# A change to a kernel

A Trainium2 kernel in raw Bass. Each change is traced through the code before it is run; then its result is given, and at the end why.

## The inputs

From the reference program:

~~~python
kernel_name = 'mk_seq_postln_d2_jaxref_r8_f47f8d'
~~~

The reference program's inputs, by name, type and shape:

~~~text
L0_attn_x: float32 [4, 512, 256]
L0_attn_q_a_w: float32 [256, 192]
L0_attn_q_a_ln_w: float32 [192]
L0_attn_q_b_w: float32 [192, 3072]
L0_attn_kv_a_w: float32 [256, 128]
L0_attn_kv_a_ln_w: float32 [64]
L0_attn_kv_b_w: float32 [64, 4096]
L0_attn_o_w: float32 [2048, 256]
L0_ffn_gate_w: int32 [1024, 256]
L0_ffn_gate_scale: float32 [1024]
L0_ffn_up_w: int32 [1024, 256]
L0_ffn_up_scale: float32 [1024]
L0_ffn_down_w: int32 [256, 1024]
L0_ffn_down_scale: float32 [256]
L1_attn_w_qkv: float32 [256, 768]
L1_attn_w_out: float32 [256, 256]
L1_ffn_up_kernel: float32 [256, 1024]
L1_ffn_up_bias: float32 [1024]
L1_ffn_down_kernel: float32 [1024, 256]
L1_ffn_down_bias: float32 [256]
~~~

## The kernel

This version passes the check below. Parts that the changes do not touch are left out, as marked.

~~~python
from contextlib import ExitStack
import numpy as np
import concourse.bass as bass
from concourse import mybir
F32 = mybir.dt.float32
BF16 = mybir.dt.bfloat16
F32R = mybir.dt.float32r
I32 = mybir.dt.int32
U32 = mybir.dt.uint32
ALU = mybir.AluOpType
ACT = mybir.ActivationFunctionType
AX = mybir.AxisListType
P = 128
ARENA = 22176
B, T, D = 4, 512, 256
TT = T // P
KD = D // P
H = 16
NP = H // 2
NOPE, ROPE, VH, LAT, QL = 128, 64, 128, 64, 192
QH = NOPE + ROPE
QA = QL + LAT + ROPE
SCALE0 = QH ** -0.5
RMS_EPS, LN_EPS = 1e-6, 1e-5
I = 1024
# ... lines 26 to 105 left out
class Mla(Heads):
    def __init__(self, sem, stage):
# ... lines 108 to 113 left out
        self.rms_ready = sem(stage + "_rms_ready")
        self.pro = sem(stage + "_pro")
        self.lat_ready = sem(stage + "_lat_ready")
        self.lat_T = sem(stage + "_lat_T")
# ... lines 118 to 123 stand in the diff
        self.nope_B = sem(stage + "_nope_B")
        self.rot_chain = sem(stage + "_rot_chain")
        self.rope_A = sem(stage + "_rope_A")
        self.rope_B = sem(stage + "_rope_B")
# ... lines 128 to 162 left out
class Chain:
    def __init__(self, engine, sem, base=0):
        self.engine, self.sem, self.base, self.n = engine, sem, base, 0
    def did(self, instruction):
        instruction.then_inc(self.sem, 1)
        self.n += 1
    def wait(self):
        self.engine.wait_ge(self.sem, self.base + self.n)
def build(nc, w, cos_tok, sin_tok, cos_rows, sin_rows, out):
    ctx = ExitStack()
    with ctx:
        def sb(name, shape, dt=F32):
            return ctx.enter_context(nc.sbuf_tensor(name, shape, dt))
        def sem(name):
            return ctx.enter_context(nc.semaphore(name))
        x_tok = sb("x_tok", [P, B * TT, D])
        x_s = sb("x_s", [P, TT, D])
        xT = sb("xT", [P, KD, T])
        ident = sb("ident", [P, P])
# ... lines 182 to 211 left out
        arena = sb("arena", [P, ARENA])
        def view(at, dims, dt=F32):
            words = int(np.prod(dims)) // (2 if dt == BF16 else 1)
            assert at + words <= ARENA, (at, dims)
            v = arena[:, at:at + words]
            if dt != F32:
                v = v.bitcast(dt)
            if len(dims) == 1:
                return v
            names = "abcd"[:len(dims)]
            return v.rearrange(f"p ({' '.join(names)}) -> p {' '.join(names)}", **dict(zip(names, dims)))
        ctx_tok = view(0, [TT, H * LAT])
        ctxT = view(4096, [NP, T])
        weff = view(8192, [NP, 2, 2, P])
        wvo = view(12288, [NP, D])
        wst = view(14336, [2, 2, P])
        wqa = view(14848, [KD, QA])
        ctab = view(15488, [TT, ROPE])
        stab = view(15744, [TT, ROPE])
        crow = view(16000, [T])
# ... lines 232 to 238 stand in the diff
        sq = view(21126, [TT, D])
        lnq = view(22150, [2])
        lnkv = view(22152, [1])
        ssq = view(22154, [2, TT])
        lnr = view(22162, [2, TT])
        rms = sb("rms", [P, 2, TT])
# ... lines 245 to 249 left out
        wqT = view(4096, [4, QL])
        wkvT = view(4864, [2, 4, LAT])
# ... lines 252 to 255 left out
        qst = view(0, [H, T], BF16)
        kst = view(4096, [H, T], BF16)
        parts = view(8192, [4, 3, T], BF16)
        left = view(11264, [2, T])
# ... lines 260 to 262 left out
        rec = view(18432, [TT, H])
        rec_kept = view(18496, [TT, H])
        ctx1T = view(18560, [KD, T])
        recT = view(19584, [T])
# ... lines 267 to 272 stand in the diff
            if i == 0:
                return pT01[:, m, :].rearrange("p (j t) -> p j t", j=3)
            return pT23[:, m, 0:i + 2, (i - 1) * P:i * P]
        wg_made, wu_made, wd_made = view(0, [KD, I]), view(2048, [KD, I]), view(4096, [KI, D])
        wu, wg, wd = view(8192, [KD, I]), view(10240, [KD, I]), view(17024, [KI, D])
        hT = view(0, [KI, T])
        gate = view(4096, [2, T])
        def probs_of(hh, q):
            return probs[hh][:, sum(PROBS[:q]):sum(PROBS[:q + 1])]
        bank = [ctx.enter_context(nc.psum_tensor(f"bank{i}", [P, 512], F32)) for i in range(8)]
        scores_bank, pT_bank, fold_bank, n_bank, ctx_bank = bank[0:3], bank[3:5], bank[5], bank[6], bank[7]
        qa_bank, ctxT_bank, lat_bank = (bank[2], bank[5], bank[6], bank[0]), (bank[3], bank[4], bank[1], bank[7]), \
# ... lines 285 to 287 left out
        scratch = nc.dram_tensor("qk_parts", [B, 4, P // HD, HD, 3, T], BF16, kind="Internal").ap()
# ... lines 289 to 291 left out
        st = [None, Mla(sem, "mla"), Ffn0(sem, "ffn0"), Mha(sem, "mha"), Ffn1(sem, "ffn1")]
# ... lines 293 to 296 left out
        def _(sp):
# ... lines 298 to 300 left out
            def load_heads(i):
                heads, ow = ((g.heads0_loaded, g.ow0_loaded), (g.heads1_loaded, g.ow1_loaded))[i % 2]
                sp.dma_start(qb0s[i % 2], q_b[0:P, i, :, :]).then_inc(heads, 16)
                sp.dma_start(qb1s[i % 2][0:QL - P], q_b[P:QL, i, :, :]).then_inc(heads, 16)
                sp.dma_start(kvbs[i % 2][0:LAT], kv_b[:, i, :, :]).then_inc(heads, 16)
                sp.dma_start(owbs[i % 2], o_w[:, i, :, :]).then_inc(ow, 16)
            for to, src in ((lnq[:, 0:1], w["L0_attn_q_a_ln_w"][0:P]),
                            (lnq[0:QL - P, 1:2], w["L0_attn_q_a_ln_w"][P:QL]),
                            (lnkv[0:LAT], w["L0_attn_kv_a_ln_w"])):
                sp.dma_start(to, src.rearrange("(p a) -> p a", a=1)).then_inc(g.norms_loaded, 16)
# ... lines 311 to 318 left out
                sp.wait_ge(g.folded, 2 * i - 2)
                sp.wait_ge(g.fold_a, 5 * i - 6)
                load_heads(i)
# ... lines 322 to 343 stand in the diff
                sp.dma_start(x_s[:], x_tok[:, 0:TT, :]).then_inc(st[s].xs_loaded, 16)
                with sp.Fori(1, B) as b:
# ... lines 346 to 352 stand in the diff
            sp.wait_ge(st[1].pv_done, H * B)
            sp.dma_start(wd, int_weights[2]).then_inc(g.ffn_loaded, 16)
            xs_loads(2)
# ... lines 356 to 361 left out
            def store_parts(b):
                sp.wait_ge(s3.cut, 12 * b + 12)
                sp.dma_start(scratch[bass.ds(b, 1)].rearrange("o m h d c t -> (h d) (o m) c t"), parts)\
                  .then_inc(s3.scratch_stored, 16)
            with sp.Fori(1, B) as b:
                sp.wait_ge(s3.xs_T, 2 * b)
                sp.wait_ge(st[2].ln_done, TT * b + TT + 1)
                sp.dma_start(x_s[:], x_tok[:, bass.ds(TT * b, TT), :]).then_inc(s3.xs_loaded, 16)
                store_parts(b - 1)
            store_parts(B - 1)
            def load_stack(b, half):
                for blk in range(NBLK):
                    for to, m, part in ((qst, half, PARTS_Q[blk]), (kst, 2 + half, PARTS_K[blk])):
                        sp.dma_start(to[blk * HD:(blk + 1) * HD, half * 8:half * 8 + 8, :],
                                     scratch[bass.ds(b, 1), m, :, :, part, :]
# ... lines 377 to 380 left out
            with sp.Fori(1, B) as b:
# ... lines 382 to 385 left out
            with sp.Fori(0, B) as b:
                sp.wait_ge(st[4].ln_done, TT * b + TT + 1)
                sp.dma_start(x_out[:, bass.ds(TT * b, TT), :], x_tok[:, bass.ds(TT * b, TT), :])\
# ... lines 389 to 391 left out
        def _(pool):
            def stage_values(n, hh, first=False):
                z = st[3]
                head = 2 * n + hh
                if not first:
                    pool.wait_ge(z.pv_done, head - 1)
                    pool.tensor_copy(vst[hh][:, :, :, bass.ds((head + 6) % 8 * HD, HD)],
                                     zeros[:, 0:2 * TT * HD].rearrange("p (a b c) -> p a b c", a=2, b=TT)).then_inc(z.v_cleared, 1)
                values = v_tok[:, bass.ds(n // NP * TT, TT), bass.ds(head % H * HD, HD)]
                hi, lo = (vst[hh][:, m, :, bass.ds(head % 8 * HD, HD)] for m in range(2))
                pool.tensor_copy(hi, values).then_inc(z.v_hi, 1)
                pool.wait_ge(z.v_hi, head + 1)
                pool.tensor_tensor(lo, values, hi.bitcast(F32), ALU.subtract).then_inc(z.v_staged, 1)
            pool.dma_start(wqa[:, :, 0:QL], w["L0_attn_q_a_w"].rearrange("(k p) n -> p k n", p=P))\
                .then_inc(g.qa_loaded, 16)
            pool.dma_start(wqa[:, :, QL:QA], w["L0_attn_kv_a_w"].rearrange("(k p) n -> p k n", p=P))\
                .then_inc(g.qa_loaded, 16)
            pool.memset(ident[:], 0.0).then_inc(g.primed, 1)
# ... lines 410 to 421 left out
            for m in (ident, ident_bf):
# ... lines 423 to 429 left out
            for to, name in ((gsc, "L0_ffn_gate_scale"), (usc, "L0_ffn_up_scale"), (dsc, "L0_ffn_down_scale"),
                             (ubias, "L1_ffn_up_bias")):
                pool.dma_start(to[:], w[name].rearrange("(i p) -> p i", p=P),
                               allow_slow_non_contiguous=True).then_inc(g.scales_loaded, 16)
            pool.dma_start(dbias[:], w["L1_ffn_down_bias"].rearrange("(a n) -> a n", a=1).broadcast_to([P, D]))\
# ... lines 435 to 439 left out
            chain = Chain(pool, g.q_steps)
            for m in range(2):
                pool.wait_ge(g.q_ready, m + 1)
                for half in range(2):
                    mags = q_abs[:, m, half * 1024:half * 1024 + 1024]
                    blocks = mags.rearrange("p (n k) -> p n k", k=BS)
                    of = slice(half * 32, half * 32 + 32)
                    if m or half:
                        pool.wait_ge(g.w4_quantised, 2 * m + half)
                    chain.did(pool.tensor_tensor(blocks, blocks, q_inv[:, m, of].unsqueeze(2)
                                                 .broadcast_to([P, 32, BS]), ALU.mult))
                    for n, mid in enumerate(MIDS):
                        step = 0.5 if n < 4 else 1.0 if n < 6 else 2.0
                        chain.wait()
                        to = q_acc if n == 0 else q_cmp
                        chain.did(pool.tensor_scalar(to[:], mags, mid, step, ALU.is_ge, ALU.mult))
                        if n:
                            chain.wait()
                            chain.did(pool.tensor_tensor(q_acc[:], q_acc[:], q_cmp[:], ALU.add))
                    chain.wait()
                    pool.tensor_tensor(blocks, q_acc[:].rearrange("p (n k) -> p n k", k=BS),
                                       q_scale[:, m, of].unsqueeze(2).broadcast_to([P, 32, BS]), ALU.mult)\
# ... lines 462 to 464 left out
            for hh in range(2):
                pool.tensor_copy(vst[hh][:].rearrange("p a b c -> p (a b) c"),
                                 zeros[:].unsqueeze(1).broadcast_to([P, 2 * TT, P])).then_inc(z.v_cleared, 1)
# ... lines 468 to 471 left out
            with pool.Fori(1, B * NP) as n:
# ... lines 473 to 475 left out
        def _(pe):
            def transposed_x(b, s):
                pe.wait_ge(st[s].xs_loaded, 16 * b + 16)
                for k in range(KD):
                    for t in range(TT):
                        last = pe.transpose(bank[k][:, t * P:(t + 1) * P], x_s[:, t, k * P:(k + 1) * P], ident[:])
                    last.then_inc(st[s].xs_T, 1)
            def scores(s, n, hh, i, first):
# ... lines 484 to 489 left out
                for q in STEPS[i]:
                    to, wide = scores_bank[i], (q + 1) * P
                    o = QOFF[q]
                    if s == 1:
                        pe.matmul(to[:, o:o + wide], qT[:, hh, q * P:(q + 1) * P], kT[:, hh, 0:wide],
                                  start=True, stop=False)
                    else:
                        head = (n % NP) * 2 + hh
                        pe.matmul(to[:, o:o + wide],
                                  qst[:, bass.ds(head, 1), q * P:(q + 1) * P].rearrange("p a b -> p (a b)"),
                                  kst[:, bass.ds(head, 1), 0:wide].rearrange("p a b -> p (a b)"),
                                  start=True, stop=False)
                    last = pe.matmul(to[:, o + q * P:o + wide], ident_bf[:], mask_bf[:], start=False, stop=True)
                last.then_inc(z.scored, 1)
            def transpose_probs(s, n, hh, i):
                z = st[s]
                pe.wait_ge(z.exped, 8 * n + 4 * hh + (2, 3, 4)[i])
                to = pT_bank[(3 * hh + i) % 2] if s == 1 else pT_bank3[i]
                for q in STEPS[i]:
                    for j in range(q + 1):
                        o = QOFF[q] + j * P
                        last = pe.transpose(to[:, o:o + P], probs_of(hh, q)[:, j * P:(j + 1) * P], ident[:])
                last.then_inc(z.probs_T, 1)
            def contexts3(n, hh, tiles, half, stop=False):
                z = st[3]
                if tiles == 0:
                    pe.wait_ge(z.pT0_copied, 2 * n + hh + 1)
                    pe.wait_ge(z.v_staged, 2 * n + hh + 1)
                    products = ((0, 0, pT01[:, :, 0:2 * P]), (1, P, pT01[:, :, 2 * P:3 * P]))
                else:
                    pe.wait_ge(z.pT2_copied, 2 * n + hh + 1)
                    products = [(j, 2 * P, pT23[:, :, j, :]) for j in range(3)]
                    products.append((3, 3 * P, pT23[:, :, 3, P:2 * P]))
# ... lines 523 to 528 left out
            def contexts(s, n, hh, i):
# ... lines 530 to 533 left out
                wide = LAT + 1
                for q in STEPS[i]:
                    for j in range(q + 1):
                        last = pe.matmul(ctx_bank[:, q * wide:(q + 1) * wide],
                                         pT[i][:, QOFF[q] + j * P:QOFF[q] + (j + 1) * P],
# ... lines 539 to 555 stand in the diff
                if sums_of is not None:
                    pe.wait_ge(st[1].res_done, 2 * sums_of + 3)
                if not first and not second:
                    contexts(1, n - 1, hh, 2)
                for i in range(3):
                    if not first:
                        transpose_probs(1, *last, i)
                    if i == 2 and fold:
# ... lines 564 to 566 left out
                    if i == 2 and fold:
# ... lines 568 to 593 left out
                                         start=(k == 0), stop=(k == KD - 1))
                    last.then_inc(z.qa_out, 1)
            def fold_first(b):
                z = st[1]
# ... lines 598 to 609 stand in the diff
                n0 = NP * b
                head1(n0, 0, first=True, fold=True)
                head1(n0, 1, second=True, sums_of=None if first else b - 1)
                with pe.Fori(1, NP - 1) as p:
                    head1(n0 + p, 0, fold=True)
# ... lines 615 to 626 left out
            def transposed_contexts(b):
                z = st[1]
                pe.wait_ge(z.ctx_out, H * b + H + 1)
                for c in range(NP):
                    if c >= 4:
                        pe.wait_ge(z.ctxT_a, NP * b + c - 3)
                    for t in range(TT):
                        last = pe.transpose(ctxT_bank[c % 4][:, t * P:(t + 1) * P], ctx_tok[:, t, c * P:(c + 1) * P], ident[:])
# ... lines 635 to 644 left out
            def out_rec(b):
# ... lines 646 to 648 left out
                for t in range(TT):
                    last = pe.transpose(ctx_half[1][0:H, t * P:(t + 1) * P], rec_kept[:, t, :], ident[:])
# ... lines 651 to 670 left out
            def sequence3(b, first=False):
# ... lines 672 to 674 left out
                if first:
# ... lines 676 to 678 left out
                    with pe.Fori(1, 4) as p:
# ... lines 680 to 701 left out
                with pe.Fori(5, NP) as p:
# ... lines 703 to 718 left out
            def fold(i, buffer, loads):
                qb0, qb1, kvb, owb = qb0s[buffer], qb1s[buffer], kvbs[buffer], owbs[buffer]
                pe.wait_ge((g.heads0_loaded, g.heads1_loaded)[buffer], 48 * loads)
                for h in range(4):
                    if h == 3:
                        pe.wait_ge(g.kv_scaled, i + 1)
                    to = bank[h // 2][:, (h % 2) * QL:(h % 2 + 1) * QL]
                    pe.transpose(to[:, 0:P], qb0[:, h, 0:NOPE], ident[:])
                    last = pe.transpose(to[:, P:QL], qb1[0:QL - P, h, 0:NOPE], ident[0:QL - P, 0:QL - P])
                    if h % 2:
                        last.then_inc(g.fold_T, 1)
                for v in range(2):
                    for h in range(4):
                        o = (v * 4 + h) * LAT
                        last = pe.transpose(bank[2][:, o:o + LAT], kvb[0:LAT, h, v * P:(v + 1) * P],
                                            ident[0:LAT, 0:LAT])
# ... lines 735 to 737 left out
                for h in range(4):
                    pe.matmul(bank[3][:, h * LAT:(h + 1) * LAT], wqT[:, h, 0:P], wkvT[:, 0, h, :],
                              start=True, stop=True)
                for h in range(4):
                    last = pe.matmul(bank[4][0:LAT, h * LAT:(h + 1) * LAT], wqT[:, h, P:QL], wkvT[:, 0, h, :],
# ... lines 743 to 797 left out
            def ffn0(b, more):
# ... lines 799 to 801 left out
                for i in range(KI):
                    if i >= 2:
                        pe.wait_ge(z.h_ready, KI * b + i - 1)
                    for m, weights in enumerate((wg, wu)):
                        to = bank[2 + 2 * (i % 2) + m]
                        for k in range(KD):
                            last = pe.matmul(to[:, :], weights[:, k, i * P:(i + 1) * P], xT[:, k, :],
# ... lines 809 to 861 left out
            with pe.Fori(0, B - 1) as b:
# ... lines 863 to 884 left out
            with pe.Fori(0, B - 1) as b:
# ... lines 886 to 895 left out
            with pe.Fori(1, B) as b:
# ... lines 897 to 900 left out
            with pe.Fori(0, B - 1) as b:
# ... lines 902 to 912 left out
        def _(act):
            copy = lambda to, src, scale=1.0: act.activation(to, src, ACT.Copy, scale=scale)
# ... lines 915 to 924 left out
            def copy_hi(n, hh, i):
# ... lines 926 to 928 left out
                copy(pT_part(i, 0), pT_bank3[i][:, 0:wide].rearrange("p (j t) -> p j t", t=P)).then_inc(z.hi_copied, 1)
            def nope(n, hh):
                z = st[1]
# ... lines 932 to 937 stand in the diff
                    if fold and hh and i == 1:
# ... lines 939 to 944 stand in the diff
                if after_first:
                    after_first()
                head1(n0, 1, fold=True)
                with act.Fori(1, NP - 1) as p:
                    head1(n0 + p, 0, fold=True)
                    head1(n0 + p, 1, fold=True)
# ... lines 951 to 960 left out
            def rec_out(b):
                z = st[3]
                act.wait_ge(z.rec_T, b + 1)
                copy(recT[0:H, :], ctx_half[1][0:H, :]).then_inc(z.recT_copied, 1)
            def sequence3(b, first=False):
# ... lines 966 to 969 left out
                if first:
                    with act.Fori(1, 4) as p:
# ... lines 972 to 983 left out
                copy(ctx1T[:, 0, :], ctx_half[0][:, :]).then_inc(z.ctxT_a, 1)
                with act.Fori(5, NP) as p:
                    head3(n0 + p, 0)
                    head3(n0 + p, 1)
            def copy_in(s, b):
                act.wait_ge(st[s].xs_T, 2 * b + 1)
                copy(xT[:, 0, :], bank[0][:, :]).then_inc(st[s].xT_a, 1)
# ... lines 991 to 997 left out
            def fold(i, buffer, loads):
                act.wait_ge((g.heads0_loaded, g.heads1_loaded)[buffer], 48 * loads)
                for k, src in enumerate((qb0s[buffer], qb1s[buffer])):
                    rows = P if k == 0 else QL - P
                    for hh in range(2):
                        act.activation(
                            weff[0:rows, bass.ds(2 * i, 2), k, 1, (1 - hh) * ROPE:(2 - hh) * ROPE],
                            src[0:rows, hh::2, NOPE:QH], ACT.Copy, scale=lnq_s[0:rows, k:k + 1])\
                            .then_inc(g.fold_a, 1)
                act.wait_ge(g.fold_T, 3 * i + 2)
                copy(wqT[:, 2:4, :].rearrange("p a b -> p (a b)"), bank[1][:, 0:2 * QL]).then_inc(g.fold_T_a, 1)
                act.wait_ge(g.folded, 2 * i + 2)
                copy(wvo[:, bass.ds(2 * i, 2), :].rearrange("p a b -> p (a b)"), bank[5][:, :]).then_inc(g.fold_a, 1)
            with act.Fori(0, 2) as twice:
                for buffer in range(2):
                    fold(2 * twice + buffer, buffer, twice + 1)
            for n in range(1, 20, 2):
                act.wait_ge(g.prep_T, n + 1)
                copy(prep_to[n], bank[n % 8][:, :]).then_inc(g.prep_a, 1)
            z = st[1]
            act.wait_ge(g.consts_ready, 7)
            def enter(b):
                copy_in(1, b)
                for t in (2, 3):
                    act.wait_ge(z.qa_out, TT * b + t + 1)
                    copy(qkv[:, t, :], qa_bank[t][:, 0:QA]).then_inc(z.qa_a, 1)
            def rsqrt_means(b):
                for c, width in enumerate((QL, LAT)):
                    act.wait_ge(z.sums_ready, 2 * b + c + 1)
                    act.activation(lnr[:, c, :], ssq[:, c, :], ACT.Ln, bias=eps_rms[:, 0:1], scale=1.0 / width)\
                        .then_inc(z.rms_chain, 1)
# ... lines 1029 to 1043 stand in the diff
            pairs1(0)
            with act.Fori(1, B) as b:
                enter(b)
                copy_contexts(b - 1, range(0, 2))
# ... lines 1048 to 1061 left out
            with act.Fori(0, B - 1) as b:
# ... lines 1063 to 1068 left out
            with act.Fori(0, B) as b:
                copy_in(3, b)
                act.wait_ge(z.scratch_stored, 16 * b + 1)
                for m in range(4):
                    act.wait_ge(z.qk_out, 4 * b + m + 1)
                    copy(parts[:, m, 0, :], bank[2 + m][:, :], scale=HD ** -0.5 if m < 2 else 1.0)\
                        .then_inc(z.first_cut, 1)
                act.wait_ge(z.v_out, b + 1)
                for half in range(2):
                    copy(v_tok[:, bass.ds(TT * b + 2 * half, 2), :],
                         bank[6 + half][:, :].rearrange("p (t d) -> p t d", t=2)).then_inc(z.v_copied, 1)
            for n in range(1, 8, 2):
                act.wait_ge(g.w4_T, n + 1)
                copy(w4_to[n], bank[n][:, :]).then_inc(g.w4_a, 1)
            sequence3(0, first=True)
            with act.Fori(1, B) as b:
# ... lines 1085 to 1090 left out
            def copy_in_hi(b):
                for k in range(KD):
                    act.wait_ge(z.xs_T, 2 * b + k + 1)
                    copy(xT_parts[0][:, k, :], bank[k][:, :]).then_inc(z.xT_a, 1)
# ... lines 1095 to 1102 left out
            with act.Fori(0, B - 1) as b:
# ... lines 1104 to 1109 left out
        def _(dve):
            copy = dve.tensor_copy
# ... lines 1112 to 1118 left out
            def copy_probs(n, hh, i):
# ... lines 1120 to 1122 left out
                copy(pT[i][:, 0:wide], pT_bank[(3 * hh + i) % 2][:, 0:wide])\
                    .then_inc((z.pT0_copied, z.pT1_copied, z.pT2_copied)[i], 1)
            def cut_probs(n, hh, i):
# ... lines 1126 to 1129 left out
                dve.tensor_tensor(lo, pT_bank3[i][:, 0:wide].rearrange("p (j t) -> p j t", t=P), hi.bitcast(F32), ALU.subtract)\
                    .then_inc((z.pT0_copied, z.pT1_copied, z.pT2_copied)[i], 1)
            def invert_sums(n, hh):
# ... lines 1133 to 1135 left out
                dve.reciprocal(rec[:, :, bass.ds(u % H, 1)], rsum[:, hh, :].unsqueeze(2)).then_inc(z.rec_ready, 1)
            def contexts_out(n, hh):
                z = st[1]
                wide = LAT + 1
# ... lines 1140 to 1145 left out
                dve.tensor_tensor(ctx_tok[:, :, bass.ds((u % H) * (wide - 1), wide - 1)], banked[:, :, 0:wide - 1],
                                  rsum[:, 0, :].unsqueeze(2).broadcast_to([P, TT, wide - 1]), ALU.mult)\
                    .then_inc(z.ctx_out, 1)
            def rope_start(n):
                z = st[1]
                dve.wait_ge(z.r_out, n + 1)
                dve.tensor_tensor(rot[:, 0, :], fold_bank[:, :], crow, ALU.mult).then_inc(z.rot_chain, 1)
                dve.stream_shuffle(rot[:, 1, :], fold_bank[:, :], SWAP).then_inc(z.rot_chain, 1)
            def rope_swapped(n):
                z = st[1]
                dve.wait_ge(z.rot_chain, 3 * n + 2)
                dve.tensor_tensor(rot[:, 1, :], rot[:, 1, :], srow, ALU.mult).then_inc(z.rot_chain, 1)
            def rope_sum(n, hh):
                z = st[1]
                dve.wait_ge(z.rot_chain, 3 * n + 3)
# ... lines 1161 to 1166 stand in the diff
                    maxima(1, n, hh, i)
                    if i == 1 and between:
                        between()
                    if i == 0 and not first and not second:
                        contexts_out(n - 1, hh)
                    if not first:
                        copy_probs(*last, i)
                    if fold and hh:
                        if i == 0:
# ... lines 1176 to 1181 stand in the diff
            def scale_codes():
                dve.wait_ge(g.prep_d, 10)
                dve.wait_ge(g.prep_a, 10)
                chain = Chain(dve, g.amax_chain)
                for m in range(2):
                    chain.did(dve.tensor_reduce(q_amax[:, m, :], w4[m][:].rearrange("p (n k) -> p n k", k=BS), AX.X,
                                                ALU.max, apply_absolute_value=True))
                    chain.did(dve.tensor_scalar(q_abs[:, m, :].bitcast(U32), w4[m][:].bitcast(U32), 0x7FFFFFFF, None,
                                                ALU.bitwise_and))
                chain.wait()
                chain.did(dve.tensor_scalar(q_amax[:], q_amax[:], 1e-30, None, ALU.max))
                chain.wait()
                chain.did(dve.tensor_scalar(q_scale[:].bitcast(U32), q_amax[:].bitcast(U32), 0x7F800000, None,
                                            ALU.bitwise_and))
                chain.wait()
                chain.did(dve.tensor_scalar(q_scale[:], q_scale[:], 0.25, None, ALU.mult))
                chain.wait()
                dve.reciprocal(q_inv[:], q_scale[:]).then_inc(g.q_ready, 2)
            def pairs1(b, first=False):
                n0 = NP * b
                head1(n0, 0, first=True, fold=True)
# ... lines 1203 to 1208 left out
                head1(n0, 1, second=True, fold=True, between=None if first else lambda: norm(1, b - 1))
                with dve.Fori(1, NP - 1) as p:
                    head1(n0 + p, 0, fold=True)
                    head1(n0 + p, 1, fold=True)
# ... lines 1213 to 1228 left out
            def keep_rec(b):
                z = st[3]
                dve.wait_ge(z.rec_ready, H * b + H + 1)
                copy(rec_kept, rec).then_inc(z.rec_kept, 1)
                dve.wait_ge(z.rec_kept, b + 1)
            def half1_out(b):
                z = st[3]
                dve.wait_ge(z.pv_done, H * b + H)
                copy(ctx1T[:, 1, :], ctx_half[1][:, :]).then_inc(z.ctxT_d, 1)
            def normalise(b, half):
# ... lines 1239 to 1243 left out
                dve.tensor_tensor(ctx1T[:, half, :], ctx1T[:, half, :], ctx_half[1][:, :], ALU.mult)\
                    .then_inc(z.ctxT_d, 1)
            def sequence3(b, first=False):
                n0 = NP * b
                if first:
                    head3(n0, 0, first=True)
                    head3(n0, 1)
                    with dve.Fori(1, 4) as p:
# ... lines 1252 to 1268 left out
                with dve.Fori(5, NP) as p:
# ... lines 1270 to 1280 left out
            def copy_in(s, b):
                dve.wait_ge(st[s].xs_T, 2 * b + 2)
                copy(xT[:, 1, :], bank[1][:, :]).then_inc(st[s].xT_d, 1)
            def add(s, b, half, banks):
# ... lines 1285 to 1288 left out
                dve.tensor_tensor(res[:, 2 * half:2 * half + 2, :],
                                  banks[half][:, :].rearrange("p (t d) -> p t d", t=2),
                                  x_tok[:, bass.ds(TT * b + 2 * half, 2), :], ALU.add).then_inc(z.res_done, 1)
            def statistics(s, b):
                z = st[s]
                chain = Chain(dve, z.ln_chain, (5 if s == 4 else 4) * b)
                dve.wait_ge(z.res_done, 2 * b + 3)
                if s == 4:
                    chain.did(dve.tensor_tensor(res[:], res[:], dbias[:].unsqueeze(1).broadcast_to([P, TT, D]),
                                                ALU.add))
                    chain.wait()
                for t in range(TT):
                    chain.did(dve.bn_stats(bn6[:, t, :], res[:, t, :]))
                chain.wait()
# ... lines 1303 to 1305 left out
            def norm(s, b):
                z = st[s]
                dve.wait_ge(z.rstd_ready, b + 1)
                for t in range(TT):
                    dve.tensor_scalar(x_tok[:, bass.ds(TT * b + t, 1), :].rearrange("p a d -> p (a d)"),
                                      res[:, t, :], mv[:, t, 0:1], rstd[:, t:t + 1],
                                      ALU.subtract, ALU.mult).then_inc(z.ln_done, 1)
# ... lines 1313 to 1315 left out
                statistics(s, b)
                norm(s, b)
            primed = [st[1].ctx_out, st[3].rec_ready, st[3].scratch_stored]
# ... lines 1319 to 1325 stand in the diff
                .then_inc(g.lnq_scaled, 1)
            dve.wait_ge(g.lnq_scaled, 1)
            def fold(i, buffer, loads):
                dve.wait_ge((g.heads0_loaded, g.heads1_loaded)[buffer], 48 * loads)
                flat = kvbs[buffer][0:LAT].rearrange("p a b -> p (a b)")
                dve.tensor_scalar(flat, flat, lnkv[0:LAT, 0:1], None, ALU.mult).then_inc(g.kv_scaled, 1)
                dve.wait_ge(g.fold_T, 3 * i + 1)
                copy(wqT[:, 0:2, :].rearrange("p a b -> p (a b)"), bank[0][:, 0:2 * QL]).then_inc(g.fold_T_d, 1)
                dve.wait_ge(g.fold_T, 3 * i + 3)
                copy(wkvT.rearrange("p a b c -> p (a b c)"), bank[2][:, :]).then_inc(g.fold_T_d, 1)
                dve.wait_ge(g.folded, 2 * i + 1)
                for k, rows in enumerate((P, QL - P)):
                    dve.tensor_scalar(weff[0:rows, bass.ds(2 * i, 2), k, 0, :],
                                      bank[3 + k][0:rows, 0:2 * P].rearrange("p (a b) -> p a b", a=2),
                                      lnq_s[0:rows, k:k + 1], None, ALU.mult).then_inc(g.fold_d, 1)
            with dve.Fori(0, 2) as twice:
                for buffer in range(2):
                    fold(2 * twice + buffer, buffer, twice + 1)
            for n, ints in enumerate((gate_i, up_i)):
# ... lines 1345 to 1347 left out
            for k in range(KD):
                dve.tensor_scalar(down_i[:, k, :].bitcast(F32), down_i[:, k, :], -ZERO, dsc[:, k:k + 1],
                                  ALU.add, ALU.mult).then_inc(g.ints_cast, 1)
            for n in range(0, 20, 2):
                dve.wait_ge(g.prep_T, n + 1)
                copy(prep_to[n], bank[n % 8][:, :]).then_inc(g.prep_d, 1)
            z = st[1]
            dve.wait_ge(g.prep_T, 20)
            dve.memset(kaug[:, :, 3 * LAT:3 * LAT + 1], 1.0)
            dve.wait_ge(g.x_loaded, 16)
            dve.wait_ge(g.tables_loaded, 64)
            def enter(b):
                for t in (0, 1):
                    dve.wait_ge(z.qa_out, TT * b + t + 1)
# ... lines 1362 to 1368 stand in the diff
                dve.tensor_reduce(ssq[:, 1, :], sq[:, :, QL:QL + LAT], AX.X, ALU.add).then_inc(z.sums_ready, 1)
                kr = qkv[:, :, QL + LAT:QA]
                chain.did(dve.tensor_tensor(krot[:, 0], kr, ctab, ALU.mult))
                chain.did(dve.tensor_tensor(krot[:, 1, :, 0::2], kr[:, :, 1::2], stab[:, :, 0::2], ALU.mult))
                chain.did(dve.tensor_tensor(krot[:, 1, :, 1::2], kr[:, :, 0::2], stab[:, :, 1::2], ALU.mult))
# ... lines 1374 to 1394 stand in the diff
            pairs1(0, first=True)
            with dve.Fori(1, B) as b:
                copy_in(1, b)
# ... lines 1398 to 1407 left out
            def hidden(b):
                for i in range(KI):
                    dve.wait_ge(z.gated, KI * b + i + 1)
                    dve.scalar_tensor_tensor(hT[:, i, :], bank[3 + 2 * (i % 2)][:, :], usc[:, i:i + 1],
                                             gate[:, i % 2, :], ALU.mult, ALU.mult).then_inc(z.h_ready, 1)
            with dve.Fori(0, B - 1) as b:
# ... lines 1414 to 1420 left out
            with dve.Fori(0, B) as b:
                copy_in(3, b)
                for m in range(4):
# ... lines 1424 to 1427 left out
                    dve.scalar_tensor_tensor(left[:, 0, :], bank[2 + m][:, :], HD ** -0.5 if m < 2 else 1.0,
                                             parts[:, m, 0, :], ALU.mult, ALU.subtract).then_inc(z.cut, 1)
                    dve.wait_ge(z.cut, c + 1)
                    copy(parts[:, m, 1, :], left[:, 0, :]).then_inc(z.cut, 1)
                    dve.wait_ge(z.cut, c + 2)
                    dve.tensor_tensor(parts[:, m, 2, :], left[:, 0, :], parts[:, m, 1, :], ALU.subtract)\
# ... lines 1434 to 1439 left out
            for n in range(0, 8, 2):
                dve.wait_ge(g.w4_T, n + 1)
                copy(w4_to[n], bank[n][:, :]).then_inc(g.w4_d, 1)
            sequence3(0, first=True)
            with dve.Fori(1, B) as b:
# ... lines 1445 to 1448 left out
            def copy_in_lo(b):
                for k in range(KD):
                    dve.wait_ge(z.xT_a, 2 * b + k + 1)
                    dve.tensor_tensor(xT_parts[1][:, k, :], bank[k][:, :], xT_parts[0][:, k, :].bitcast(F32),
                                      ALU.subtract).then_inc(z.xT_d, 1)
            def cut_hidden(b):
                for i in range(KI):
# ... lines 1456 to 1459 left out
                    copy(hi, gate[:, i % 2, :]).then_inc(z.h_hi, 1)
                    dve.wait_ge(z.h_hi, KI * b + i + 1)
                    dve.tensor_tensor(lo, gate[:, i % 2, :], hi.bitcast(F32), ALU.subtract).then_inc(z.h_ready, 1)
            copy_in_lo(0)
            with dve.Fori(0, B - 1) as b:
# ... lines 1465 to 1473 left out
def _rope_tables():
    inv = (np.float32(1.0) / np.float32(500000.0) ** (np.arange(0, ROPE, 2, dtype=np.float32) / np.float32(ROPE)))
    angle = np.outer(np.arange(T, dtype=np.float32), inv.astype(np.float32)).astype(np.float32)
    cos, sin = np.cos(angle), np.sin(angle)
    cos2 = np.repeat(cos, 2, axis=1)
    sin2 = np.stack([-sin, sin], axis=2).reshape(T, ROPE)
    rows = [np.ascontiguousarray(np.tile(t.T, (2, 1))) for t in (cos2, sin2)]
    return cos2.astype(np.float32), sin2.astype(np.float32), rows[0].astype(np.float32), rows[1].astype(np.float32)
def kernel(**inputs):
# ... lines 1483 to 1494 left out
    out = nc.dram_tensor("out_0", (B, T, D), F32, kind="ExternalOutput").ap()
# ... lines 1496 to 1498 left out
~~~

## The check

Each version is built for the chip and then run in the instruction-level simulator with its race detector on. The run must end, and the outputs must be finite and agree with the reference within bounds. A version can fail by a data race, a semaphore race, a deadlock, NaN or inf, wrong values, a read of memory that it has not written, or a refusal by the build. The simulator fills memory that was never written with NaN and refuses most reads of bytes that still belong to an earlier tile.

## Change 1, to the kernel above

~~~diff
--- before.py
+++ after.py
@@ -118,6 +118,8 @@
         self.lat_d = sem(stage + "_lat_d")
         self.lat_a = sem(stage + "_lat_a")
         self.wst_loaded = sem(stage + "_wst_loaded")
+        self.w_first = sem(stage + "_w_first")
+        self.w_cut = sem(stage + "_w_cut")
         self.r_out = sem(stage + "_r_out")
         self.n_out = sem(stage + "_n_out")
         self.nope_A = sem(stage + "_nope_A")
@@ -232,7 +234,6 @@
         srow = view(16512, [T])
         qkv = view(17024, [TT, QA])
         kaug = view(18304, [TT, 3 * LAT + 1])
-        qnT = view(19078, [2, T])
         kT = view(20102, [2, T])
         qT = view(21126, [2, T])
         rot = view(17024, [2, T])
@@ -267,6 +268,10 @@
         vst = [sb(f"vst{hh}", [P, 2, TT, P], F32R) for hh in range(2)]
         pT01 = sb("pT01", [P, 2, 3 * P], F32R)
         pT23 = sb("pT23", [P, 2, TT, 2 * P], F32R)
+        flat01, flat23 = pT01[:].rearrange("p a b -> p (a b)"), pT23[:].rearrange("p a b c -> p (a b c)")
+        w_hi = flat01[:, 0:512].rearrange("p (k r c) -> p k r c", k=2, r=2)
+        w_lo = flat01[:, 512:768].rearrange("p (r c) -> p r c", r=2)
+        qn_hi, qn_lo = (flat23[:, 2 * T * m:2 * T * (m + 1)].rearrange("p (k t) -> p k t", k=2) for m in range(2))
         xT_parts = [vst[m][:].rearrange("p a b c -> p (a b c)").rearrange("p (k t) -> p k t", k=KD) for m in range(2)]
         h_parts = pT23[:].rearrange("p a b c -> p (a b c)").rearrange("p (i m t) -> p i m t", i=2, m=2)
         def pT_part(i, m):
@@ -322,22 +327,26 @@
             sp.dma_start(x_tok[:], x_in).then_inc(g.x_loaded, 16)
             sp.wait_ge(g.fold_d, 2 * 4)
             sp.wait_ge(g.fold_a, 5 * 4)
-            sp.dma_start(wst, weff[:, 0]).then_inc(st[1].wst_loaded, 16)
+            def load_pair(pair):
+                sp.dma_start(wst[:, 0], weff[:, bass.ds(pair, 1), 0].rearrange("p a r c -> p (a r) c"))\
+                  .then_inc(st[1].wst_loaded, 16)
+                for r in (0, QL - P):
+                    sp.dma_start(wst[r:r + QL - P, 1], weff[0:QL - P, bass.ds(pair, 1), 1]
+                                 .rearrange("p a r c -> p (a r) c")).then_inc(st[1].wst_loaded, 16)
+            load_pair(0)
             sp.wait_ge(g.prep_d, 6)
             sp.wait_ge(g.prep_a, 6)
             for to, made in zip(int_weights, (wu_made, wg_made, wd_made)):
                 sp.dma_start(to, made).then_inc(g.ffn_stored, 16)
+            def next_pairs(b):
+                with sp.Fori(0, NP) as p:
+                    sp.wait_ge(st[1].w_cut, NP * b + p + 1)
+                    load_pair((p + 1) % NP)
             with sp.Fori(0, B - 1) as b:
                 sp.wait_ge(st[1].xs_T, 2 * b + 2)
                 sp.dma_start(x_s[:], x_in[:, bass.ds(TT * b + TT, TT), :]).then_inc(st[1].xs_loaded, 16)
-                with sp.Fori(0, NP) as p:
-                    sp.wait_ge(st[1].n_out, NP * b + p + 1)
-                    sp.dma_start(wst, weff[:, bass.ds((p + 1) % NP, 1)].rearrange("p a b c d -> p (a b) c d"))\
-                      .then_inc(st[1].wst_loaded, 16)
-            with sp.Fori(0, NP - 1) as p:
-                sp.wait_ge(st[1].n_out, NP * (B - 1) + p + 1)
-                sp.dma_start(wst, weff[:, bass.ds(p + 1, 1)].rearrange("p a b c d -> p (a b) c d"))\
-                  .then_inc(st[1].wst_loaded, 16)
+                next_pairs(b)
+            next_pairs(B - 1)
             def xs_loads(s):
                 sp.wait_ge(st[s - 1].xs_T, KD * B)
                 sp.wait_ge(st[s - 1].ln_done, TT + 1)
@@ -346,7 +355,7 @@
                     sp.wait_ge(st[s].xs_T, 2 * b)
                     sp.wait_ge(st[s - 1].ln_done, TT * b + TT + 1)
                     sp.dma_start(x_s[:], x_tok[:, bass.ds(TT * b, TT), :]).then_inc(st[s].xs_loaded, 16)
-            sp.wait_ge(st[1].wst_loaded, 16 * NP * B)
+            sp.wait_ge(st[1].wst_loaded, 48 * (NP * B + 1))
             sp.wait_ge(g.ffn_stored, 48)
             sp.dma_start(wu, int_weights[0]).then_inc(g.ffn_loaded, 16)
             sp.dma_start(wg, int_weights[1]).then_inc(g.ffn_loaded, 16)
@@ -539,17 +548,17 @@
                                          kaug[:, j, 2 * LAT:3 * LAT + 1], start=(j == 0), stop=(j == q))
                 if i == 2:
                     last.then_inc(z.pv_done, 1)
+            def fold_queries(to, r):
+                pe.matmul(to[:, :], w_hi[:, 0, r, :], qn_hi[:, 0, :], start=True, stop=False)
+                pe.matmul(to[:, :], w_hi[:, 0, r, :], qn_lo[:, 0, :], start=False, stop=False)
+                pe.matmul(to[:, :], w_lo[:, r, :], qn_hi[:, 0, :], start=False, stop=False)
+                pe.matmul(to[:, :], w_hi[:, 1, r, :], qn_hi[:, 1, :], start=False, stop=False)
+                return pe.matmul(to[:, :], w_hi[0:QL - P, 1, r, :], qn_lo[0:QL - P, 1, :], start=False, stop=True)
             def fold_rope(n):
-                z = st[1]
-                pe.wait_ge(z.wst_loaded, 16 * n + 16)
-                pe.matmul(fold_bank[:, :], wst[:, 0, 1, :], qnT[:, 0, :], start=True, stop=False)
-                pe.matmul(fold_bank[:, :], wst[0:QL - P, 1, 1, :], qnT[0:QL - P, 1, :], start=False, stop=True)\
-                  .then_inc(z.r_out, 1)
+                pe.wait_ge(st[1].w_cut, n + 1)
+                fold_queries(fold_bank, 1).then_inc(st[1].r_out, 1)
             def fold_nope(n):
-                z = st[1]
-                pe.matmul(n_bank[:, :], wst[:, 0, 0, :], qnT[:, 0, :], start=True, stop=False)
-                pe.matmul(n_bank[:, :], wst[0:QL - P, 1, 0, :], qnT[0:QL - P, 1, :], start=False, stop=True)\
-                  .then_inc(z.n_out, 1)
+                fold_queries(n_bank, 0).then_inc(st[1].n_out, 1)
             def head1(n, hh, first=False, second=False, fold=False, sums_of=None):
                 last = (n, 0) if hh else (n - 1, 1)
                 scores(1, n, hh, 0, first)
@@ -598,12 +607,11 @@
                 pe.wait_ge(z.lat_ready, b + 1)
                 for c in range(4):
                     for t in range(TT):
-                        rows = LAT if c == 1 else P
-                        src = (qkv[:, t, 0:P], qkv[:, t, P:QL], kaug[:, t, 0:P], kaug[:, t, LAT:3 * LAT])[c]
-                        last = pe.transpose(lat_bank[c][0:rows, t * P:(t + 1) * P], src, ident[:])
+                        src = (qkv[:, t, 0:P], qkv[:, t, P:2 * P], kaug[:, t, 0:P], kaug[:, t, LAT:3 * LAT])[c]
+                        last = pe.transpose(lat_bank[c][:, t * P:(t + 1) * P], src, ident[:])
                     last.then_inc(z.lat_T, 1)
-                pe.wait_ge(z.lat_d, 2 * b + 2)
-                pe.wait_ge(z.lat_a, 2 * b + 2)
+                pe.wait_ge(z.lat_d, 3 * b + 3)
+                pe.wait_ge(z.lat_a, 3 * b + 3)
                 fold_rope(NP * b)
                 fold_nope(NP * b)
             def pairs1(b, first=False):
@@ -932,6 +940,10 @@
                 act.wait_ge(z.n_out, n + 1)
                 rows = slice(0, LAT) if hh == 0 else slice(LAT, P)
                 copy(qT[rows, hh, :], n_bank[rows, :]).then_inc((z.nope_A, z.nope_B)[hh], 1)
+            def cut_weights(n):
+                z = st[1]
+                act.wait_ge(z.wst_loaded, 48 * n + 48)
+                copy(w_hi, wst).then_inc(z.w_first, 1)
             def head1(n, hh, fold=False):
                 for i in range(3):
                     exps(1, n, hh, i)
@@ -939,6 +951,7 @@
                         nope(n + 1, 0)
                 if fold and hh:
                     nope(n + 1, 1)
+                    cut_weights(n + 2)
             def pairs1(b, after_first=None):
                 n0 = NP * b
                 head1(n0, 0, fold=True)
@@ -1029,15 +1042,17 @@
                 act.wait_ge(z.rms_chain, 2 * b + 2)
                 act.activation(rms[:], lnr[:], ACT.Exp, scale=-0.5).then_inc(z.rms_ready, 1)
             def latents(b):
-                for c, to in ((0, qnT), (2, kT)):
+                for c, to in enumerate((qn_hi[:, 0, :], qn_hi[:, 1, :], kT[:, 0, :])):
                     act.wait_ge(z.lat_T, 4 * b + c + 1)
-                    copy(to[:, 0, :], lat_bank[c][:, :]).then_inc(z.lat_a, 1)
+                    copy(to, lat_bank[c][:, :]).then_inc(z.lat_a, 1)
                 nope(NP * b, 0)
                 nope(NP * b, 1)
+                cut_weights(NP * b + 1)
             def copy_contexts(b, tiles):
                 for c in tiles:
                     act.wait_ge(z.ctx_T, NP * b + c + 1)
                     copy(ctxT[:, c, :], ctxT_bank[c % 4][:, :]).then_inc(z.ctxT_a, 1)
+            cut_weights(0)
             enter(0)
             rsqrt_means(0)
             latents(0)
@@ -1161,6 +1176,13 @@
                 rows = slice(LAT, P) if hh == 0 else slice(0, LAT)
                 dve.tensor_tensor(qT[rows, hh, :], rot[rows, 0, :], rot[rows, 1, :], ALU.add)\
                     .then_inc((z.rope_A, z.rope_B)[hh], 1)
+            def cut_weights(n):
+                z = st[1]
+                dve.wait_ge(z.w_first, n + 1)
+                low = slice(QL - P, P)
+                dve.tensor_tensor(w_lo, wst[:, 0], w_hi[:, 0].bitcast(F32), ALU.subtract)
+                dve.tensor_tensor(w_hi[low, 1], wst[low, 1], w_hi[low, 1].bitcast(F32), ALU.subtract)\
+                    .then_inc(z.w_cut, 1)
             def head1(n, hh, first=False, second=False, fold=False, between=None):
                 last = (n, 0) if hh else (n - 1, 1)
                 for i in range(3):
@@ -1176,6 +1198,8 @@
                             rope_swapped(n + 1)
                         else:
                             rope_sum(n + 1, i - 1)
+                if fold and hh:
+                    cut_weights(n + 2)
                 if fold and not hh:
                     dve.wait_ge(st[1].rope_B, n + 1)
                     rope_start(n + 1)
@@ -1319,7 +1343,6 @@
             primed += [x for s in range(1, 5) for x in (st[s].res_done, st[s].ln_done)]
             for n, x in enumerate(primed):
                 dve.memset(primes[:, n:n + 1], 0.0).then_inc(x, 1)
-            dve.memset(weff[QL - P:P, :, 1], 0.0)
             dve.wait_ge(g.norms_loaded, 48)
             dve.tensor_scalar(lnq_s[:, 0:1], lnq[:, 0:1], SCALE0, None, ALU.mult)
             dve.tensor_scalar(lnq_s[0:QL - P, 1:2], lnq[0:QL - P, 1:2], SCALE0, None, ALU.mult)\
@@ -1362,7 +1385,7 @@
                     copy(qkv[:, t, :], qa_bank[t][:, 0:QA]).then_inc(z.qa_d, 1)
                 dve.wait_ge(z.qa_d, 2 * b + 2)
                 dve.wait_ge(z.qa_a, 2 * b + 2)
-                chain = Chain(dve, z.pro, 5 * b)
+                chain = Chain(dve, z.pro, 7 * b)
                 chain.did(dve.tensor_tensor(sq, qkv[:, :, 0:QL + LAT], qkv[:, :, 0:QL + LAT], ALU.mult))
                 chain.wait()
                 dve.tensor_reduce(ssq[:, 0, :], sq[:, :, 0:QL], AX.X, ALU.add).then_inc(z.sums_ready, 1)
@@ -1374,21 +1397,30 @@
                 chain.wait()
                 chain.did(dve.tensor_tensor(kaug[:, :, LAT:2 * LAT], krot[:, 0], krot[:, 1], ALU.add))
                 dve.wait_ge(z.rms_ready, b + 1)
-                dve.tensor_tensor(qkv[:, :, 0:QL], qkv[:, :, 0:QL],
-                                  rms[:, 0, :].unsqueeze(2).broadcast_to([P, TT, QL]), ALU.mult)
                 for o in (0, 2 * LAT):
                     last = dve.tensor_tensor(kaug[:, :, o:o + LAT], qkv[:, :, QL:QL + LAT],
                                              rms[:, 1, :].unsqueeze(2).broadcast_to([P, TT, LAT]), ALU.mult)
-                last.then_inc(z.lat_ready, 1)
+                chain.did(last)
+                chain.wait()
+                chain.did(dve.tensor_tensor(qkv[:, :, QL:2 * P], qkv[:, :, P:QL],
+                                            rms[:, 0, :].unsqueeze(2).broadcast_to([P, TT, QL - P]), ALU.mult))
+                chain.wait()
+                dve.tensor_tensor(qkv[:, :, 0:QL], qkv[:, :, 0:QL],
+                                  rms[:, 0, :].unsqueeze(2).broadcast_to([P, TT, QL]), ALU.mult)\
+                   .then_inc(z.lat_ready, 1)
             def latents(b):
-                dve.wait_ge(z.lat_T, 4 * b + 2)
-                copy(qnT[0:QL - P, 1, :], lat_bank[1][0:QL - P, :]).then_inc(z.lat_d, 1)
+                for c, rows in enumerate((P, QL - P)):
+                    dve.wait_ge(z.lat_a, 3 * b + c + 1)
+                    dve.tensor_tensor(qn_lo[0:rows, c, :], lat_bank[c][0:rows, :], qn_hi[0:rows, c, :].bitcast(F32),
+                                      ALU.subtract).then_inc(z.lat_d, 1)
                 dve.wait_ge(z.lat_T, 4 * b + 4)
                 copy(kT[:, 1, :], lat_bank[3][:, :]).then_inc(z.lat_d, 1)
                 rope_start(NP * b)
                 rope_swapped(NP * b)
                 rope_sum(NP * b, 0)
                 rope_sum(NP * b, 1)
+                cut_weights(NP * b + 1)
+            cut_weights(0)
             copy_in(1, 0)
             enter(0)
             latents(0)
~~~

### Trace

1. Hunks in order.
- Semaphores `w_first`, `w_cut` are added to `Mla`.
- The view `qnT` is dropped.
- `w_hi`, `w_lo` alias `pT01`; `qn_hi`, `qn_lo` alias `pT23`.
- SP: `load_pair` makes three DMAs (48 counts) into `wst`; `next_pairs` waits on `w_cut`; the final wait is `48 * (NP * B + 1)`.
- PE: `fold_queries` makes five F32R matmuls into `fold_bank` or `n_bank`; `fold_rope` waits `w_cut`; the latent transpose c=1 takes 128 columns; `lat_d`/`lat_a` waits become `3*b+3`.
- ACT: `cut_weights`, in `head1`, in `latents` and once at the start; `latents` copies three tiles.
- DVE: `cut_weights` likewise; the `weff` memset is gone; `pro` base is `7 * b`; `enter` is reordered with a duplicate into `qkv[:, :, QL:2 * P]`; `latents` writes `qn_lo`.

2. Shapes. `pT01` holds 2*384 = 768 words: `w_hi` takes 0..511 (2*2*128), `w_lo` 512..767 (2*128). `pT23` holds 2*4*256 = 2048 words; `qn_hi` is 0..1023 and `qn_lo` 1024..2047. All fit exactly. No allocation grows. Does any stage-1 code already use `pT01` or `pT23`? Both are allocated next to this hunk; printed users are `pT_part`, `contexts3` and `h_parts`, of stages 3 and 4. Stage 1's `pT[i]` is defined in left-out lines. `pT23` follows at once with visible lines up to the banks. No conflict is shown.

3. Does the algebra hold? `w_hi[:, 1]` is first the rounded copy of `wst[:, 1]`, whose partitions 64..127 hold a second copy of `weff[0:64, pair, 1]` (r = 0 and r = 64). DVE then replaces partitions 64..127 with `wst - w_hi`, the low part. `qn_hi[:, 1]` has the upper queries in 0..63 and, from `qkv[:, :, QL:2 * P]`, the same queries in 64..127. The fourth matmul therefore gives hi*hi + lo*hi, and the fifth, on 64 rows, hi*lo. For chunk 0 the first three give the same terms. Only lo*lo is dropped, so the sum is close to fp32. `start` is on the first matmul only, as the Trainium skill's PSUM page asks, with all 128 output partitions covered.

4. Written before read? `weff[64:128, :, 1]` loses its memset; is it still read? `load_pair` reads `weff[0:QL - P, ..., 1]` only, and `weff[:, ..., 0]` is full from the folds. `qn_lo[64:128, 1]` is never written, but the fifth matmul reads `qn_lo[0:QL - P, 1, :]`. Closed.

5. `enter`. DVE multiplies out of `qkv[:, :, QL:QL + LAT]` into `kaug`, then overwrites columns 192..255. `chain.did(last)` and `chain.wait()` separate them; the duplicate reads raw columns 128..191; another `chain.wait()` precedes the in-place scaling of 0..191. The counts are sq 1, krot 2..4, kaug 5, `last` 6, duplicate 7. Seven per batch fits `7 * b`; batch 1 starts its first wait at 8. The two sums read `sq`, not `qkv`. `lat_ready` sits on the final op, after waits on both chains. Closed.

6. Latent hand-over, b=0. PE raises `lat_T` to 4. ACT copies banks c=0,1,2, `lat_a` 1..3. DVE waits `lat_a` 1 before bank 0 and 2 before bank 1, so the ACT read of each bank is over before the DVE read; the PSUM page's collision warning is met. DVE adds two plus one for `kT`, `lat_d` = 3. PE waits 3 and 3. At b=3 the waits are 12 and 12. Each subtraction has one PSUM input, which is legal.

7. DMA counting. `load_pair(0)` gives 48; ACT's `cut_weights(0)` waits 48. Load n+1 follows `w_cut >= n + 1`, so no DMA of the next group can fill the count of the former; the DMA page's warning about two transfers sharing a semaphore is answered, since the wait is for the full group. Loads number 1 + 32 = 33. Cuts: 0 at the start; per batch n0+1 in `latents`, n0+2 at `head1(n0, 1)`, then n0+3..n0+8 for p=1..6. For b=3 the last is 32, waiting 48*33 = 1584, equal to the total. SP's last wait is also 1584. The last `next_pairs` wait is `w_cut >= 32`, met by cut 31 at `head1(29, 1)`. `wu` overwrites `weff` only after 1584. Closed.

8. Overwrites of weights. Can ACT's `cut_weights(n + 2)` overwrite `w_hi` while PE or DVE uses pair n+1? ACT has just passed `nope(n + 1, 1)`, which waits `n_out >= n + 2`. That count comes from the last matmul of `fold_nope(n + 1)`; matmuls complete in program order by the TensorE page, so `fold_rope(n + 1)` is over, and that had waited on `w_cut >= n + 2`, so DVE's cut is over. DVE's writes to `w_lo` and `w_hi[low, 1]` follow `w_first`. `wst` is reloaded after `w_cut`, which sits on the second DVE op; the first op precedes it on a strict FIFO whose next op, starting in another quadrant, is held until earlier ones finish (Vector page). The two ops share no output. Closed.

9. Query buffers across batches. For b=1 ACT writes `qn_hi` after `lat_T >= 5`, issued by PE after every fold of batch 0. DVE's read of `qn_hi` was covered by PE's `lat_d` wait. `qn_lo` follows `lat_a`. Closed.

10. Deadlock? First trip: ACT cut 0's own wait needs only folds and SP; DVE cut 0 follows; PE `fold_rope(0)` waits `w_cut` 1. DVE `latents` waits on `r_out`, then at cut 1 on `w_first` 2, from ACT after `n_out` 1 and load 1; load 1 follows `w_cut` 1 and batch 0's `xs_T` 2, both earlier. SP also needs `prep_d`/`prep_a` 6, which precede on both engines.
Middle trip, n=3: DVE at the end of `head1(3, 1)` waits `w_first` 6. ACT needs its three `exps(3, 1, i)`, whose maxima DVE has already done, `n_out` 5 and load 5. `rope_start(n + 1)` in DVE's hh=0 trip consumes `r_out` 5, so PE folds pair 4 at hh=0 of n=3, needing `w_cut` 5, cut 4 at the end of n=2. No cycle. The hidden wait lines of `nope` and `exps` are unaltered.
Last trip: cut 32 has its load and nobody waits on it; both engines run past it.

11. Legality. F32R outputs from ACT copy and DVE subtract, with `.bitcast(F32)` inputs, are SBUF element-aligned; both inputs of the low-half subtraction start at partition 64, the same quadrant. Stationary [128,128] and [64,128], moving 512 columns fit one bank. The semaphore total cannot be formed.

12. Weighing: no fault follows from the printed lines. The riskiest access is ACT's rewrite of `w_hi` for pair n+2, closed by `act.wait_ge(z.n_out, n + 1)` in `nope` behind PE's `w_cut` wait. Remaining doubt lies in left-out lines. The forecast is a pass.

Verdict before the run: it passes the check (chance of passing: 84 in 100).

### Result

The version passed the check.

## Why change 1 passed

A near version failed with a data race:

~~~text
RaceCondition: Single-core race (core 0)
READ(arena) without proper synchronization with prior op WRITE(arena) which is DVE instruction #279, but this READ is only synchronized with DVE instructions through #278.
Prior Instruction I-5632 : DVE TensorTensor wait:S[mla_qa_a]>=R[DVE_tmp_5603] out=[dt.float32@arena_set+21126:[[22176, 128], [1, 1024]]] in=[dt.float32@arena_set+17024:[[22176, 128], [320, 4], [1, 256]], dt.float32@arena_set+17024:[[22176, 128], [320, 4], [1, 256]]] op=AluOpType.mult  update:S[mla_pro]++1
[cut]
~~~

From that version to this one:

~~~diff
--- before.py
+++ after.py
@@ -1386,5 +1386,5 @@
                 dve.wait_ge(z.qa_d, 2 * b + 2)
                 dve.wait_ge(z.qa_a, 2 * b + 2)
-                chain = Chain(dve, z.pro, 6 * b)
+                chain = Chain(dve, z.pro, 7 * b)
                 chain.did(dve.tensor_tensor(sq, qkv[:, :, 0:QL + LAT], qkv[:, :, 0:QL + LAT], ALU.mult))
                 chain.wait()
~~~

The riskiest place is the counting in `enter`. This change adds two `chain.did` steps there: `last` and the duplicate into `qkv[:, :, QL:2 * P]`. Each batch now raises `z.pro` by seven: the `sq` product, three `krot` products, the `kaug` sum, `last` and the duplicate. `chain = Chain(dve, z.pro, 7 * b)` keeps the base equal to that count, so in batch 1 the wait after the square is for 7 + 1 = 8.

The near version has `6 * b`. In batch 1 that wait asks for 6 + 1 = 7, which batch 0 already left in the semaphore, so it holds nothing back. The message names the unprotected write: the DVE multiply into `arena_set+21126`, the view `sq`, that updates `mla_pro`. The read is cut off. Likely it is the following `tensor_reduce` of `sq`, synchronized only through #278, one short of #279.

The deciding rule comes from the code: `Chain.wait` waits for `self.base + self.n`, so the base must equal all earlier increments. The Trainium skill's Vector engine page adds that the DRAIN does not make a same-engine read-after-write safe. The near version on a chip was not run.

The trace in hindsight. The forecast was right. Step 5 decided it: it counted seven steps per batch and a first wait of 8 in batch 1, the very number the near version breaks.

One phrase there is false: "after waits on both chains". `enter` makes one `Chain`; the final multiply follows four waits on it, at counts 1, 4, 6 and 7. Step 10 also speaks of hidden wait lines of `nope`, but the body of `nope` is printed in full, and its one wait, `act.wait_ge(z.n_out, n + 1)`, stands in the diff.

The recounts in step 7 hold: 33 loads, 48 * 33 = 1584, cuts 0 to 32.

Steps 2, 8 and 10 rested partly on left-out lines: other uses of the aliased tiles, the place of the folds in PE's `head1`, and the waits in `exps`. Step 11 left the semaphore total open. The pass settles these for the build and simulator.

To carry over. When a change adds counted steps to a semaphore chain that runs once per batch, recount the increments per batch and compare them with the base multiplier, testing the first wait of the second batch.
